# A change to a kernel

A Trainium2 kernel in Tile for eight cores. Each change is traced through the code before it is run; then its result is given, and at the end why.

## The inputs

From the reference program:

~~~python
kernel_name = 'mk_seq_postln_d1_jaxref_r4_0c1eed'
~~~

The reference program's inputs, by name, type and shape, before any split over the cores:

~~~text
L0_attn_x: bfloat16 [2, 2048, 256]
L0_attn_Wd: bfloat16 [256, 256]
L0_attn_bd: bfloat16 [256]
L0_attn_Wi: bfloat16 [256, 256]
L0_attn_bi: bfloat16 [256]
L0_attn_gamma: bfloat16 [256]
L0_attn_beta: bfloat16 [256]
L0_ffn_Wg: bfloat16 [8, 256]
L0_ffn_routing_bias: bfloat16 [8]
L0_ffn_W1: bfloat16 [8, 682, 256]
L0_ffn_W2: bfloat16 [8, 682, 256]
L0_ffn_W3: bfloat16 [8, 256, 682]
L0_ffn_Ws1: bfloat16 [682, 256]
L0_ffn_Ws2: bfloat16 [682, 256]
L0_ffn_Ws3: bfloat16 [256, 682]
~~~

## The kernel

This version passes the check below.

~~~python
import numpy as np
import concourse.bass as bass
from concourse import mybir
BF = mybir.dt.bfloat16
F32 = mybir.dt.float32
ALU = mybir.AluOpType
ACT = mybir.ActivationFunctionType
X = mybir.AxisListType.X
H = 682
D = 256
REM = H - 640
EPS = 1e-5
C8 = ("core_a", "core_b", "hbm")
GROUPS = [list(range(8))]
def input_shard_spec():
    return {
        "L0_attn_x": ("core_a", ("core_b", "hbm"), None),
        "L0_ffn_W1": (C8, None, None),
        "L0_ffn_W2": (C8, None, None),
        "L0_ffn_W3": (C8, None, None),
    }
SHARED = 8
def _tables():
    import ml_dtypes
    mask = np.zeros((8, 16), dtype=np.float32)
    for p in range(8):
        for r in range(8):
            mask[p, r] = float(r // 4 == p // 4 and r < p)
    mask[:, 8:16] = 1.0 - mask[:, 0:8]
    return mask
def kernel(tc, ins, outs):
    from contextlib import ExitStack
    with ExitStack() as st:
        eng = mybir.EngineType
        st.enter_context(tc.manual_schedule(engines={eng.PE, eng.Activation, eng.DVE, eng.Pool, eng.SP}))
        _body(tc, ins, outs, st)
def _body(tc, ins, outs, st):
    nc = tc.nc
    x = ins["L0_attn_x"]
    out = outs[0]
    mask_np = _tables()
    mask_d = nc.inline_tensor(mask_np, name="k_mask")
    sb = st.enter_context(tc.sbuf_pool(name="sb", bufs=1))
    wk = st.enter_context(tc.sbuf_pool(name="wk", bufs=4))
    ps = st.enter_context(tc.psum_pool(name="ps", bufs=4))
    pm_ = st.enter_context(tc.psum_pool(name="pm", bufs=2))
    py = st.enter_context(tc.psum_pool(name="py", bufs=2))
    ident = sb.tile([128, 128], BF, name="ident")
    wT = sb.tile([9, 512], BF, name="wT")
    dr = st.enter_context(tc.tile_pool(name="dr", bufs=1, space=bass.MemoryType.DRAM))
    wT_d = dr.tile([9, 512], BF, name="wT_d")
    wB = sb.tile([128, 3, 512], BF, name="wB")
    wX = sb.tile([128, 2, 128], BF, name="wX")
    mask = sb.tile([128, 16], F32, name="mask")
    xrow = sb.tile([128, 4, D], BF, name="xrow")
    wd = sb.tile([128, 2, D], BF, name="wd")
    wi = sb.tile([128, 2, D], BF, name="wi")
    bd = sb.tile([128, 2], BF, name="bd")
    bi = sb.tile([128, D], BF, name="bi")
    rb = sb.tile([128, 8], BF, name="rb")
    gam = sb.tile([128, D], BF, name="gam")
    bet = sb.tile([128, D], BF, name="bet")
    wgn = sb.tile([8, D], BF, name="wgn")
    wgT = sb.tile([128, 2, 8], BF, name="wgT")
    w1s = sb.tile([128, 6, D], BF, name="w1s")
    w2s = sb.tile([128, 6, D], BF, name="w2s")
    w3s = sb.tile([128, 2, H], BF, name="w3s")
    w1o = sb.tile([128, 6, D], BF, name="w1o")
    w2o = sb.tile([128, 6, D], BF, name="w2o")
    w3o = sb.tile([128, 2, H], BF, name="w3o")
    stage = sb.tile([128, 5, 768], BF, name="stage")
    stage_s = sb.tile([128, 5, 768], BF, name="stage_s")
    stage_r = sb.tile([128, 6, REM], BF, name="stage_r")
    recv = [sb.tile([128, 8, 768], BF, name=f"recv{c}") for c in range(5)]
    recv_r = sb.tile([128, 9, 6, REM], BF, name="recv_r")
    wrem = sb.tile([128, 6, 384], BF, name="wrem")
    warm = sb.tile([128, 512], BF, name="warm")
    cs = sb.tile([128, 4], F32, name="cs")
    crecv = sb.tile([128, 8, 4], F32, name="crecv")
    w3rem = sb.tile([126, 3, D], BF, name="w3rem")
    orow = sb.tile([128, 4, D], BF, name="orow")
    obuf = [sb.tile([128, 8, D], BF, name=f"obuf{i}") for i in range(4)]
    zero = sb.tile([128, 512], F32, name="zero")
    def load(q, dst, src):
        q.dma_start(out=dst, in_=src)
    def rows(a):
        return a[0:640, :].rearrange("(t p) d -> p t d", p=128)
    def bcast(a):
        return a.unsqueeze(0).to_broadcast([128, D])
    own = [ins["L0_ffn_W1"][0], ins["L0_ffn_W2"][0], ins["L0_ffn_W3"][0]]
    shr = [ins["L0_ffn_Ws1"][:, :], ins["L0_ffn_Ws2"][:, :], ins["L0_ffn_Ws3"][:, :]]
    nc.vector.memset(bi[:], 0.0)
    nc.vector.memset(warm[:], 1.0)
    xv = x[0].rearrange("(t p) d -> p t d", p=128)
    load(nc.sync, xrow[:, 0:2, :], xv[:, 0:2, :])
    load(nc.scalar, xrow[:, 2:4, :], xv[:, 2:4, :])
    nc.scalar.preload_act_table(ACT.Sigmoid)
    load(nc.sync, wd[:], ins["L0_attn_Wd"][:].rearrange("(k p) e -> p k e", p=128))
    load(nc.sync, wi[:], ins["L0_attn_Wi"][:].rearrange("(k p) e -> p k e", p=128))
    load(nc.scalar, bd[:], ins["L0_attn_bd"][:].rearrange("(k p) -> p k", p=128))
    load(nc.sync, w1o[:, 0:5, :], rows(own[0]))
    load(nc.sync, w2o[:, 0:5, :], rows(own[1]))
    load(nc.sync, w3o[:], own[2].rearrange("(k p) h -> p k h", p=128))
    load(nc.sync, w1s[:, 0:5, :], rows(shr[0]))
    load(nc.sync, w2s[:, 0:5, :], rows(shr[1]))
    pid = nc.sync.partition_id()
    load(nc.sync, mask[:], mask_d[bass.ds(pid, 1), :].to_broadcast([128, 16]))
    load(nc.sync, wgn[:], ins["L0_ffn_Wg"][:, :])
    load(nc.sync, gam[:], bcast(ins["L0_attn_gamma"][:]))
    load(nc.sync, bet[:], bcast(ins["L0_attn_beta"][:]))
    load(nc.sync, rb[:], ins["L0_ffn_routing_bias"][:].unsqueeze(0).to_broadcast([128, 8]))
    def late_loads():
        load(nc.sync, w3s[:], shr[2].rearrange("(k p) h -> p k h", p=128))
        for w, a in ((w1o, own[0]), (w2o, own[1]), (w1s, shr[0]), (w2s, shr[1])):
            load(nc.sync, w[0:REM, 5, :], a[640:H, :])
    nc.gpsimd.memset(ident[:], 1.0)
    nc.gpsimd.affine_select(
        ident[:], ident[:], pattern=[[-1, 128]], compare_op=ALU.is_equal, fill=0.0, base=0, channel_multiplier=1
    )
    load(nc.gpsimd, bi[0:1, :], ins["L0_attn_bi"][:].unsqueeze(0))
    nc.gpsimd.memset(zero[:], 0.0)
    nc.gpsimd.memset(wrem[:, :, 378:384], 0.0)
    for w in (w1o, w2o, w1s, w2s):
        nc.vector.memset(w[:, 5, :], 0.0)
    pq = [sb.tile([128, 2, 192], F32, name=f"pq{i}") for i in range(2)]
    for v in pq:
        nc.gpsimd.memset(v[:, :, 0:64], 1.0)
    nhalf = sb.tile([128, 1], F32, name="nhalf")
    nc.vector.memset(nhalf[:], -0.5)
    eps_t = sb.tile([128, 1], F32, name="eps_t")
    nc.vector.memset(eps_t[:], EPS)
    cc = st.enter_context(
        tc.collective(
            replica_groups=GROUPS,
            shared_outs=[
                crecv[:],
                *[r[:] for r in recv],
                recv_r[:, 0:8],
                *[o[:] for o in obuf],
            ],
            sems=12,
        )
    )
    s_carry, s_w, s_r, s_o = cc.sems[0], cc.sems[1:6], cc.sems[6:7], cc.sems[7:12]
    def warm_up(n):
        pw = pm_.tile([128, 512], F32, name="pwarm", tag="m")
        for _ in range(n):
            nc.tensor.matmul(pw[:], warm[:, 0:128], warm[:], start=True, stop=True)
    warm_up(3)
    xT = sb.tile([128, 2, 512], BF, name="xT")
    xpt = [ps.tile([128, 2, 256], BF, name="pt", tag="h") for _ in range(2)]
    pd = [py.tile([128, 2, 256], F32, name="pd", tag="y") for _ in range(2)]
    bdf = sb.tile([128, 2], F32, name="bdf")
    dec = sb.tile([128, 2, 512], F32, name="dec")
    hl = sb.tile([128, 2, 512], BF, name="hl")
    pp = sb.tile([128, 2, 512], BF, name="pp")
    for h in range(2):
        for k in range(2):
            for i in range(2):
                nc.tensor.transpose(
                    xpt[h][:, k, i * 128 : (i + 1) * 128], xrow[:, 2 * h + i, k * 128 : (k + 1) * 128], ident[:]
                )
        for k in range(2):
            nc.vector.tensor_copy(xT[:, k, 256 * h : 256 * h + 256], xpt[h][:, k, :])
    xb = sb.tile([128, 4, D], F32, name="xb")
    for t in (0, 2):
        nc.scalar.mul(xb[:, t : t + 2, :], xrow[:, t : t + 2, :], 2.0)
    nc.scalar.copy(bdf[:], bd[:])
    def proj(w, p, m, h, start):
        for k in range(2):
            nc.tensor.matmul(
                p,
                w[:, k, m * 128 : (m + 1) * 128],
                xT[:, k, 256 * h : 256 * h + 256],
                start=start and k == 0,
                stop=k == 1,
            )
    pi = {}
    dec2 = sb.tile([128, 2, 256], F32, name="dec2")
    dec4 = sb.tile([128, 2, 192], F32, name="dec4")
    def make_xb(t0):
        v = xb[:, t0 : t0 + 2, :]
        nc.gpsimd.tensor_tensor(v, v, bet[:].unsqueeze(1).to_broadcast([128, 2, D]), ALU.add)
    def halves(h):
        return slice(256 * h, 256 * h + 256)
    def scan(dst, m, h, data, ident_el, op):
        init = ident_el if h == 0 else dst[:, m, 255:256]
        nc.vector.tensor_tensor_scan(dst[:, m, halves(h)], dec[:, m, halves(h)], data, init, ALU.mult, op)
    for h in range(2):
        for m in range(2):
            p = pi[m, h] = ps.tile([128, 512], F32, name="pi", tag="h")[:, 0:256]
            proj(wd, pd[m][:, h, :], m, h, True)
            nc.scalar.activation(dec[:, m, halves(h)], pd[m][:, h, :], ACT.Sigmoid, bias=bdf[:, m : m + 1])
            nc.tensor.matmul(p, bi[:, m * 128 : (m + 1) * 128], warm[:, 0:256], start=True, stop=False)
            proj(wi, p, m, h, False)
            scan(hl, m, h, p, 0.0, ALU.add)
            d = dec[:, m, halves(h)]
            whole = (m, h) == (0, 1)
            d2 = dec4[:, 0, 64:192] if whole else dec2[:, m, 128 * h : 128 * h + 128]
            nc.gpsimd.tensor_tensor(d2, d[:, 0:128], d[:, 128:256], ALU.mult)
            if not whole:
                nc.gpsimd.tensor_tensor(dec4[:, m, 64 * h : 64 * h + 64], d2[:, 0:64], d2[:, 64:128], ALU.mult)
    def transpose_rem(w1, w2, w3, dst):
        pt = pm_.tile([128, 4, REM], F32, name="pwr", tag="m")
        for i, w in enumerate((w1, w2)):
            for k in range(2):
                nc.tensor.matmul(
                    pt[:, 2 * i + k, :], w[:, 5, k * 128 : (k + 1) * 128], ident[:, 0:REM],
                    start=(i == 0 and k == 0), stop=True, skip_group_check=True,
                )
        nc.scalar.copy(dst[:, 0:4, :], pt[:])
        nc.scalar.copy(dst[:, 4:6, :], w3[:, :, 640:H])
    def transpose_w12(c, w1, w2, pt):
        for i, w in enumerate((w1, w2)):
            for k in range(2):
                nc.tensor.transpose(
                    pt[:, (2 * i + k) * 128 : (2 * i + k + 1) * 128], w[:, c, k * 128 : (k + 1) * 128], ident[:]
                )
    def transpose_w3(c, w3, pt):
        for k in range(2):
            nc.tensor.transpose(pt[:, k * 128 : (k + 1) * 128], w3[:, k, c * 128 : (c + 1) * 128], ident[:])
    pw = {}
    def transpose_own(c):
        pw[c] = ps.tile([128, 768], BF, name="pw", tag="h")
        transpose_w12(c, w1o, w2o, pw[c])
        transpose_w3(c, w3o, pw[c][:, 512:768])
    def stage_own(c, a=0, b=768):
        nc.scalar.copy(stage[:, c, a:b], pw[c][:, a:b])
    def transpose_shared(c):
        pt = pm_.tile([128, 512], BF, name="pws", tag="m")
        transpose_w12(c, w1s, w2s, pt)
        nc.scalar.copy(stage_s[:, c, 0:512], pt[:])
    def transpose_shared_w3(c0, c1, copy, pool=(ps, "h")):
        pt = pool[0].tile([128, c1 - c0, 256], BF, name="pws3", tag=pool[1])
        for c in range(c0, c1):
            transpose_w3(c, w3s, pt[:, c - c0, :])
        copy(stage_s[:, c0:c1, 512:768], pt[:])
    transpose_own(0)
    stage_own(0)
    nc.gpsimd.tensor_copy(cs[:, 2:4], hl[:, :, 511])
    for m, n in ((0, 192), (1, 128)):
        nc.vector.tensor_reduce(cs[:, m : m + 1], dec4[:, m, 0:n], X, ALU.mult)
    inc = cc.remote_dma_broadcast_einops(
        crecv[:], cs[:], remote_sem=s_carry, repeat="R p f -> S p R f"
    )
    cc.wait_inc(s_carry, inc, acquire=[crecv[:]])
    nc.gpsimd.tensor_copy(w3s[0:1, 0, 0:4], cs[0:1, :])
    late_loads()
    def scan_pp(m, a, b):
        init = 1.0 if a == 0 else pp[:, m, a - 1 : a]
        nc.vector.tensor_tensor_scan(pp[:, m, a:b], dec[:, m, a:b], zero[:, a:b], init, ALU.mult, ALU.add)
    scan_pp(0, 0, 256)
    scan_pp(1, 0, 256)
    scan_pp(0, 256, 384)
    def send_chunk(c):
        inc = cc.remote_dma_broadcast_einops(recv[c][:], stage[:, c, :], remote_sem=s_w[c], repeat="R p f -> S p R f")
        cc.wait_inc(s_w[c], inc, acquire=[recv[c][:]])
    send_chunk(0)
    def step(i, a, dst):
        nc.gpsimd.tensor_tensor(dst, a[:, :, 64:192], a[:, :, 64 - 2**i : 192 - 2**i], ALU.mult)
    nc.gpsimd.tensor_copy(pq[1][:, :, 64:65], dec[:, :, 384:385])
    nc.gpsimd.tensor_tensor(pq[1][:, :, 65:192], dec[:, :, 385:512], dec[:, :, 384:511], ALU.mult)
    for i in range(1, 6):
        step(i, pq[i % 2], pq[1 - i % 2][:, :, 64:192])
        if i == 1:
            make_xb(0)
    nc.scalar.preload_act_table(ACT.Abs_reciprocal_sqrt)
    transpose_own(1)
    stage_own(1)
    send_chunk(1)
    def send_rem():
        inc = cc.remote_dma_broadcast_einops(
            recv_r[:, 0:8].rearrange("p r j f -> p r (j f)"),
            stage_r[:].rearrange("p j f -> p (j f)"),
            remote_sem=s_r[0],
            repeat="R p f -> S p R f",
        )
        cc.wait_inc(s_r[0], inc, acquire=[recv_r[:, 0:8]])
    pst = [py.tile([128, 2, D], F32, name="pst", tag="y") for _ in range(2)]
    def states(t, src, rhs, first, last):
        for m in range(2):
            nc.tensor.matmul(
                pst[t // 2][:, t % 2, m * 128 : (m + 1) * 128],
                src[:, m, t * 128 : (t + 1) * 128],
                rhs[m],
                start=(first and t % 2 == 0 and m == 0),
                stop=last,
                skip_group_check=True,
            )
    for t in range(4):
        states(t, hl, [ident[:], ident[:]], True, False)
    warm_up(4)
    pg = pm_.tile([128, 2, 8], BF, name="pg", tag="m")
    for k in range(2):
        nc.tensor.transpose(pg[:, k, :], wgn[:, k * 128 : (k + 1) * 128], ident[0:8, 0:8])
    nc.scalar.copy(wgT[:], pg[:])
    transpose_own(2)
    stage_own(2)
    send_chunk(2)
    transpose_own(3)
    transpose_shared(0)
    transpose_shared(1)
    pmk = sb.tile([128, 8, 2], F32, name="pmk")
    hm = sb.tile([128, 8, 2], F32, name="hm")
    mb, mi = (mask[:, i : i + 8].unsqueeze(2).to_broadcast([128, 8, 2]) for i in (0, 8))
    nc.vector.tensor_tensor(pmk[:], crecv[:, :, 0:2], mi, ALU.max)
    nc.vector.tensor_tensor(hm[:], crecv[:, :, 2:4], mb, ALU.mult)
    car = sb.tile([128, 2, 8], F32, name="car")
    for m in range(2):
        nc.vector.tensor_tensor_scan(car[:, m, :], pmk[:, :, m], hm[:, :, m], 0.0, ALU.mult, ALU.add)
    dcar = [sb.tile([128, 128], BF, name=f"dcar{m}") for m in range(2)]
    for m in range(2):
        nc.vector.tensor_scalar(dcar[m][:], ident[:], car[:, m, 7:8], None, ALU.mult)
    def carried(t):
        states(t, pp, [dcar[0][:], dcar[1][:]], False, True)
    carried(0)
    scan_pp(1, 256, 384)
    f = pp[:, :, 383:384].to_broadcast([128, 2, 64])
    nc.gpsimd.tensor_tensor(pq[0][:, :, 64:128], pq[0][:, :, 64:128], f, ALU.mult)
    step(6, pq[0], pp[:, :, 384:512])
    make_xb(2)
    def make_wrem():
        nc.gpsimd.tensor_copy(
            wrem[:, :, 0:378].rearrange("p j (e f) -> p j e f", e=9), recv_r[:].rearrange("p e j f -> p j e f")
        )
    x1 = [sb.tile([128, D], BF, name=f"x1_{t}") for t in range(4)]
    x1T = [sb.tile([128, 2, 128], BF, name=f"x1T{t}") for t in range(4)]
    S = [dict() for _ in range(4)]
    def stats(src):
        stt = wk.tile([128, 6], F32, name="stt")
        mv = wk.tile([128, 2], F32, name="mv", bufs=8)
        nc.vector.bn_stats(stt[:], src)
        nc.vector.bn_aggr(mv[:], stt[:])
        return mv
    def rstd(mv, eng):
        rs = wk.tile([128, 1], F32, name="rs", bufs=8)
        eng.tensor_scalar(rs[:], mv[:, 1:2], EPS, None, ALU.add)
        nc.gpsimd.tensor_tensor(rs[:], rs[:], nhalf[:], ALU.pow)
        return rs
    def rstd_act(mv):
        rs = wk.tile([128, 1], F32, name="rs", bufs=8)
        nc.scalar.activation(rs[:], mv[:, 1:2], ACT.Abs_reciprocal_sqrt, bias=eps_t[:])
        return rs
    def neg_mean(mv, rs, eng):
        nm = wk.tile([128, 1], F32, name="nm", bufs=8)
        eng.tensor_scalar(nm[:], mv[:, 0:1], -1.0, None, ALU.mult)
        eng.tensor_tensor(nm[:], nm[:], rs[:], ALU.mult)
        return nm
    def pst_of(t):
        return pst[t // 2][:, t % 2, :]
    def stats_a(key, t, src):
        stt = wk.tile([128, 6], F32, name="stt")
        nc.vector.bn_stats(stt[:], src)
        S[t][key] = stt
    def stats_b(key, t):
        mv = wk.tile([128, 2], F32, name="mv", bufs=8)
        nc.vector.bn_aggr(mv[:], S[t][key][:])
        S[t][key] = mv
    def stats_c(key, t, eng=nc.vector):
        mv = S[t][key]
        S[t][key] = mv, (rstd_act(mv) if eng == "act" else rstd(mv, eng))
    def lnBa(t):
        stats_a("st1", t, pst_of(t))
    def lnBb(t):
        stats_b("st1", t)
    def lnBc(t, eng=nc.vector):
        stats_c("st1", t, eng)
    def lnEa(t):
        stats_a("st2", t, S[t]["r1"][:])
    def lnEb(t):
        stats_b("st2", t)
    def lnEc(t, eng=nc.vector):
        stats_c("st2", t, eng)
    def lnC(t):
        t1 = wk.tile([128, D], F32, name="t1")
        nc.vector.scalar_tensor_tensor(t1[:], pst_of(t), S[t]["st1"][0][:, 0:1], gam[:], ALU.subtract, ALU.mult)
        S[t]["t1"] = t1
    def lnD(t):
        r1 = wk.tile([128, D], F32, name="r1")
        nc.vector.scalar_tensor_tensor(r1[:], S[t]["t1"][:], S[t]["st1"][1][:], xb[:, t, :], ALU.mult, ALU.add)
        S[t]["r1"] = r1
    def lnBbcN(t):
        mv = wk.tile([128, 2, 2], F32, name="mv2")
        rs = wk.tile([128, 2], F32, name="rs2")
        nm = wk.tile([128, 2], F32, name="nm2")
        for i in range(2):
            nc.vector.bn_aggr(mv[:, i, :], S[t + i]["st1"][:])
        nc.gpsimd.tensor_scalar(rs[:], mv[:, :, 1], EPS, None, ALU.add)
        nc.gpsimd.tensor_tensor(rs[:], rs[:], nhalf[:].to_broadcast([128, 2]), ALU.pow)
        nc.gpsimd.tensor_scalar(nm[:], mv[:, :, 0], -1.0, None, ALU.mult)
        nc.gpsimd.tensor_tensor(nm[:], nm[:], rs[:], ALU.mult)
        for i in range(2):
            S[t + i]["rs1"], S[t + i]["nm1"] = rs[:, i : i + 1], nm[:, i : i + 1]
    def lnCD(t):
        rs, nm = S[t]["rs1"], S[t]["nm1"]
        r1 = wk.tile([128, D], F32, name="r1")
        nc.scalar.activation(r1[:], pst_of(t), ACT.Identity, bias=nm, scale=rs)
        S[t]["r1"] = r1
    def lnCD2(t):
        r1 = S[t]["r1"]
        nc.gpsimd.tensor_tensor(r1[:], r1[:], gam[:], ALU.mult)
        nc.gpsimd.tensor_tensor(r1[:], r1[:], xb[:, t, :], ALU.add)
    def lnE(t, eng=nc.vector):
        mv = stats(S[t]["r1"][:])
        S[t]["st2"] = mv, rstd(mv, eng)
    def lnF(t):
        mv, rs = S[t]["st2"]
        nc.vector.tensor_scalar(x1[t][:], S[t]["r1"][:], mv[:, 0:1], rs[:], ALU.subtract, ALU.mult)
    def lnEcN(t):
        lnEc(t, nc.gpsimd)
        S[t]["nm2"] = neg_mean(*S[t]["st2"], nc.gpsimd)
    def lnF_act(t):
        rs, nm = S[t]["st2"][1], S[t]["nm2"]
        nc.scalar.activation(x1[t][:], S[t]["r1"][:], ACT.Identity, bias=nm[:], scale=rs[:])
    def lnG(t):
        pxt = pm_.tile([128, 2, 128], BF, name="pxt", tag="m")
        for k in range(2):
            nc.tensor.transpose(pxt[:, k, :], x1[t][:, k * 128 : (k + 1) * 128], ident[:])
        S[t]["pxt"] = pxt
    def lnH(t, copy=nc.scalar.copy):
        copy(x1T[t][:], S[t]["pxt"][:])
    def lnFGH_halves(t, mid):
        mv, rs = S[t]["st2"]
        c = [slice(k * 128, k * 128 + 128) for k in range(2)]
        for k in range(2):
            nc.vector.tensor_scalar(
                x1[t][:, c[k]], S[t]["r1"][:, c[k]], mv[:, 0:1], rs[:], ALU.subtract, ALU.mult
            )
        mid()
        for k in range(2):
            pxt = pm_.tile([128, 128], BF, name="pxh", tag="m")
            nc.tensor.transpose(pxt[:], x1[t][:, c[k]], ident[:])
            nc.vector.tensor_copy(x1T[t][:, k, :], pxt[:])
    w8 = sb.tile([128, 4, 8], F32, name="w8")
    R = [None] * 4
    def router0(t0, n):
        r = {}
        pgate = pm_.tile([128, n, 8], F32, name="pgate", tag="m")
        for i in range(n):
            for k in range(2):
                nc.tensor.matmul(
                    pgate[:, i, :], x1T[t0 + i][:, k, :], wgT[:, k, :], start=(i == 0 and k == 0), stop=(k == 1),
                    skip_group_check=True,
                )
        r["gs"] = wk.tile([128, n, 8], F32, name="gs")
        nc.vector.tensor_tensor(r["gs"][:], pgate[:], rb[:].unsqueeze(1).to_broadcast([128, n, 8]), ALU.add)
        for nm, sh, dt in (("mx", 8, F32), ("msk", 8, F32), ("ex", 8, F32), ("den", 8, F32), ("sm", 1, F32), ("w9", 9, BF)):
            r[nm] = wk.tile([128, n, sh], dt, name=nm)
        nc.gpsimd.memset(r["w9"][:, :, 8:9], 1.0)
        R[t0] = r
    def router_ops(t0, n):
        r = R[t0]
        gs, mx, msk, ex, den, sm = (r[k] for k in ("gs", "mx", "msk", "ex", "den", "sm"))
        wt = w8[:, t0 : t0 + n, :]
        def bc(v):
            return v.to_broadcast([128, n, 8])
        V = nc.vector
        return [
            lambda: [V.max(mx[:, i, :], gs[:, i, :]) for i in range(n)],
            lambda: V.tensor_tensor(msk[:], gs[:], bc(mx[:, :, 3:4]), ALU.is_ge),
            lambda: V.tensor_tensor(gs[:], gs[:], bc(mx[:, :, 0:1]), ALU.subtract),
            lambda: nc.scalar.activation(ex[:], gs[:], ACT.Tanh, scale=0.5),
            lambda: V.tensor_scalar(den[:], ex[:], -1.0, 1.0, ALU.mult, ALU.add),
            lambda: V.reciprocal(den[:], den[:]),
            lambda: V.scalar_tensor_tensor(ex[:], ex[:], 1.0, den[:], ALU.add, ALU.mult),
            lambda: V.tensor_tensor(ex[:], ex[:], msk[:], ALU.mult),
            lambda: V.tensor_reduce(sm[:, :, 0], ex[:], X, ALU.add),
            lambda: V.reciprocal(sm[:], sm[:]),
            lambda: V.tensor_tensor(wt, ex[:], bc(sm[:]), ALU.mult),
            lambda: nc.gpsimd.tensor_copy(r["w9"][:, :, 0:8], wt),
        ]
    def router3(t0, n):
        pwt = pm_.tile([9, n * 128], BF, name="pwt", tag="m")
        for i in range(n):
            nc.tensor.transpose(pwt[:, i * 128 : (i + 1) * 128], R[t0]["w9"][:, i, :], ident[:])
        nc.scalar.copy(wT[:, t0 * 128 : (t0 + n) * 128], pwt[:])
    def make_wB():
        load(nc.sync, wT_d[:], wT[:])
        for e in range(9):
            load(nc.sync, wB[42 * (e % 3) : 42 * (e % 3 + 1), e // 3, :], wT_d[e : e + 1, :].to_broadcast([42, 512]))
        for i in range(2):
            load(nc.sync, wX[:, i, :], wT_d[6 + i : 7 + i, 384:512].to_broadcast([128, 128]))
    xw = [sb.tile([128, 2, 128], BF, name=f"xw{i}") for i in range(2)]
    def make_xw():
        for i in range(2):
            w = wX[:, i, :].unsqueeze(1).to_broadcast([128, 2, 128])
            nc.gpsimd.tensor_tensor(xw[i][:], x1T[3][:], w, ALU.mult)
    def make_w3rem():
        p3 = pm_.tile([126, 3, D], BF, name="p3", tag="m")
        for i in range(3):
            for k in range(2):
                nc.tensor.transpose(
                    p3[:, i, k * 128 : (k + 1) * 128], wrem[:, 4 + k, 126 * i : 126 * (i + 1)], ident[:]
                )
        nc.scalar.copy(w3rem[:], p3[:])
    acc = [sb.tile([128, D], F32, name=f"acc{t}") for t in range(4)]
    accp = sb.tile([128, D], F32, name="accp")
    ycur = [None]
    def lhs(c, e, j):
        if c == 5:
            return wrem[:, j, 126 * e : 126 * e + 128]
        if e == SHARED:
            return stage_s[:, c, j * 128 : (j + 1) * 128]
        return recv[c][:, e, j * 128 : (j + 1) * 128]
    def up_mm(g, mid={}, pool=(ps, "h")):
        t, tiles = g
        n = 128 * len(tiles)
        hh = [pool[0].tile([128, 512], F32, name=f"{pool[1]}h{i}", tag=pool[1]) for i in range(2)]
        for i in range(2):
            for k in range(2):
                for q, (c, e, _, _) in enumerate(tiles):
                    nc.tensor.matmul(
                        hh[i][:, q * 128 : (q + 1) * 128],
                        lhs(c, e, 2 * i + k),
                        xw[e - 6][:, k, :] if (t, i) == (3, 1) and e in (6, 7) else x1T[t][:, k, :],
                        start=(q == 0 and k == 0),
                        stop=(k == 1),
                        skip_group_check=True,
                    )
                if (i, k) in mid:
                    mid[i, k]()
        return hh
    def up(g, mid={}, pool=(ps, "h"), hh=None):
        t, tiles = g
        n = 128 * len(tiles)
        hh = hh or up_mm(g, mid, pool)
        s = wk.tile([128, 512], BF, name="s")
        nc.scalar.activation(s[:, 0:n], hh[0][:, 0:n], ACT.Silu)
        a = wk.tile([128, 512], BF, name="a", bufs=10)
        nc.vector.tensor_tensor(a[:, 0:n], hh[1][:, 0:n], s[:, 0:n], ALU.mult)
        if tiles[-1][0] == 5:
            q = [tl[0] for tl in tiles].index(5)
            v = a[:, q * 128 : n].rearrange("p (i f) -> p i f", i=3)
            nc.vector.tensor_tensor(v, v, wB[:, :, t * 128 : (t + 1) * 128], ALU.mult)
        return a
    def combine(t, e, y):
        if e == "fin":
            return
        if isinstance(e, tuple):
            e, first = e
            tmp = accp if first else wk.tile([128, D], F32, name="tmp")
            nc.scalar.activation(tmp[:], y, ACT.Copy, scale=w8[:, t, e : e + 1])
            if not first:
                nc.gpsimd.tensor_tensor(accp[:], accp[:], tmp[:], ALU.add)
        elif e == "init":
            nc.vector.tensor_tensor(acc[t][:], y, x1[t][:], ALU.add)
        elif e == "add":
            nc.vector.tensor_tensor(acc[t][:], y, acc[t][:], ALU.add)
        else:
            nc.vector.scalar_tensor_tensor(acc[t][:], y, w8[:, t, e : e + 1], acc[t][:], ALU.mult, ALU.add)
    def down(g, a):
        t, tiles = g
        for q, (c, e, first, last) in enumerate(tiles):
            n = 126 if c == 5 else 128
            if first:
                ycur[0] = py.tile([128, 512], F32, name="y", tag="y")
            y = ycur[0][:, 0:D]
            if c == 5:
                rhs = w3rem[:, e, :]
            elif e == SHARED:
                rhs = stage_s[:, c, 512:768]
            else:
                rhs = recv[c][:, e, 512:768]
            nc.tensor.matmul(y, a[0:n, q * 128 : (q + 1) * 128], rhs, start=first, stop=last not in (None, "fin"))
            if last is not None:
                combine(t, last, y)
    def unit(tiles, key):
        return [(c, e, i == 0, key if i == len(tiles) - 1 else None) for i, (c, e) in enumerate(tiles)]
    def fours(t, tiles):
        assert len(tiles) % 4 == 0
        return [(t, tiles[i : i + 4]) for i in range(0, len(tiles), 4)]
    S4 = unit([(c, SHARED) for c in range(4)], "init")
    SR = unit([(4, SHARED), (5, 0), (5, 1), (5, 2)], "add")
    def experts(chunks):
        return [x for e in range(8) for x in unit([(c, e) for c in chunks], e)]
    hi = sb.tile([128, D], BF, name="hi")
    lo = sb.tile([128, D], BF, name="lo")
    def split_acc():
        nc.gpsimd.tensor_copy(hi[:], acc[3][:])
        nc.gpsimd.tensor_tensor(lo[:], acc[3][:], hi[:], ALU.subtract)
    def add_acc(v):
        nc.tensor.matmul(ycur[0][:, 0:D], ident[:], v[:], start=False, stop=v is lo)
    def total(t):
        return ycur[0][:, 0:D] if t == 3 else acc[t][:]
    def fin1(t, eng=nc.gpsimd):
        mv = stats(total(t))
        S[t]["st3"] = mv, (rstd_act(mv) if eng == "act" else rstd(mv, eng))
    ov = out[:, :, :].rearrange("b s d -> (b s) d").rearrange("(r t p) d -> t p r d", r=8, t=4, p=128)
    def fin2(t, parts=1):
        mv, rs = S[t]["st3"]
        if t == 3:
            rb3 = rs[:].to_broadcast([128, D])
            nc.vector.scalar_tensor_tensor(orow[:, t, :], total(t), mv[:, 0:1], rb3, ALU.subtract, ALU.mult)
            return
        nc.vector.tensor_scalar(orow[:, t, :], total(t), mv[:, 0:1], rs[:], ALU.subtract, ALU.mult)
        cc.remote_dma_broadcast_einops(obuf[t][:], orow[:, t, :], remote_sem=s_o[0], repeat="R p f -> S p R f")
    def write_first():
        cc.wait_inc(s_o[0], 48, acquire=[o[:] for o in obuf[0:3]])
        for t in range(3):
            n = 64 if t == 2 else 128
            for h in range(0, 128, n):
                p = slice(h, h + n)
                nc.sync.dma_start(out=ov[t][p], in_=obuf[t][p])
    def write_last(parts):
        t = 3
        for q in range(parts):
            p = slice(q * 128 // parts, (q + 1) * 128 // parts)
            inc = cc.remote_dma_broadcast_einops(
                obuf[t][p], orow[p, t, :], remote_sem=s_o[1 + q], repeat="R p f -> S p R f"
            )
            cc.wait_inc(s_o[1 + q], inc, acquire=[obuf[t][p]])
            nc.sync.dma_start(out=ov[t][p], in_=obuf[t][p])
    hooks = {}
    def at(i, f, *a):
        hooks.setdefault(i, []).append((f, a))
    def s4(t):
        return [(t, S4)]
    def sr(t):
        return [(t, SR)]
    lnBa(0)
    lnBb(0)
    lnBc(0, "act")
    lnC(0)
    transpose_shared(2)
    transpose_shared(3)
    stage_own(3, 0, 512)
    transpose_own(4)
    carried(1)
    warm_up(3)
    carried(2)
    lnD(0)
    lnEa(0)
    lnEb(0)
    lnEc(0, "act")
    lnBa(1)
    stage_own(3, 512)
    send_chunk(3)
    stage_own(4)
    def lnB1():
        lnBb(1)
        lnBc(1, "act")
        nc.scalar.preload_act_table(ACT.Silu)
    lnFGH_halves(0, lnB1)
    lnC(1)
    lnD(1)
    lnEa(1)
    hh0 = up_mm(s4(0)[0], {(0, 0): lambda: router0(0, 1)})
    carried(3)
    r0 = router_ops(0, 1)
    lnEb(1)
    r0[0]()
    lnEc(1)
    LO, HI = (0, 1, 2, 3), (4, 5, 6, 7)
    def q4(c, es):
        return (0, [(c, e, False, None) for e in es])
    groups = [
        *s4(0), q4(0, LO), q4(0, HI), *s4(1), q4(1, LO), q4(1, HI), q4(2, HI), q4(2, LO),
        *s4(2), q4(3, LO), *s4(3), q4(4, LO), q4(3, HI), q4(4, HI),
    ]
    acts = {}
    NQ = len(groups)
    def down_unit(e, chunks, pool=None):
        if e >= 4 and pool is not None or (e, chunks) in ((3, T3), (7, T2), (1, P2)):
            y = pm_.tile([128, 512], F32, name="ym", tag="m")[:, 0:D]
        else:
            y = py.tile([128, 512], F32, name="y", tag="y")[:, 0:D]
        for i, c in enumerate(chunks):
            a = acts[c, e // 4]
            q = e % 4
            nc.tensor.matmul(
                y, a[:, q * 128 : (q + 1) * 128], recv[c][:, e, 512:768], start=i == 0, stop=i == len(chunks) - 1
            )
        combine(0, e if pool is None else (e, pool), y)
    def up_q(i):
        t, tiles = groups[i]
        a = up(groups[i], mids.get(i, {}), hh=hh0 if i == 0 else None)
        if tiles[0][1] == SHARED:
            acts["s", t] = groups[i], a
        else:
            acts[tiles[0][0], tiles[0][1] // 4] = a
    def down_s(t):
        down(*acts["s", t])
    P2, P3 = (0, 1), (0, 1, 2)
    T2, T3 = (3, 4), (2, 3, 4)
    downs = {
        2: [(down_s, 0)],
        5: [(down_s, 1), (down_unit, 0, P2)],
        6: [(down_unit, 1, P2), (lnEa, 3), (down_unit, 2, P2), (lnEb, 3), (lnEcN, 3)],
        7: [(down_unit, 3, P2)],
        8: [(down_unit, 4, P3), (down_unit, 5, P3, True)],
        9: [(down_s, 2), (down_unit, 6, P3)],
        10: [(down_unit, 7, P3, False)],
        11: [(down_s, 3)],
        12: [(down_unit, 0, T3), (down_unit, 1, T3, False)],
        13: [(down_unit, 2, T3), (down_unit, 3, T3, False)],
        14: [(down_unit, 4, T2), (down_unit, 5, T2, False), (down_unit, 6, T2)],
        15: [(down_unit, 7, T2)],
    }
    mids = {2: {(0, 1): lambda: (lnG(1), lnH(1))}, 7: {(0, 1): lambda: (lnG(2), lnH(2))}, 9: {(0, 1): lambda: (lnG(3), lnH(3))}}
    up_q(0)
    r0[1]()
    r0[2]()
    lnF(1)
    lnBa(2)
    transpose_shared_w3(0, 2, nc.scalar.copy)
    transpose_shared_w3(2, 4, nc.scalar.copy, (pm_, "m"))
    r0[3]()
    lnBa(3)
    lnBbcN(2)
    up_q(1)
    for f in r0[4:7]:
        f()
    def more():
        for f in r0[7:9]:
            f()
    def more2():
        for f in r0[9:]:
            f()
    def late_rem():
        transpose_rem(w1o, w2o, w3o, stage_r)
        transpose_rem(w1s, w2s, w3s, recv_r[:, SHARED])
    at(2, more)
    at(3, lnCD, 2)
    at(3, lnCD2, 2)
    at(3, lnCD, 3)
    at(3, send_chunk, 4)
    at(3, more2)
    at(4, transpose_shared, 4)
    at(4, lnEa, 2)
    at(4, lnEb, 2)
    at(4, lnEcN, 2)
    at(5, lnCD2, 3)
    at(6, lnF_act, 2)
    at(5, transpose_shared_w3, 4, 5, nc.scalar.copy, (pm_, "m"))
    at(8, lnF_act, 3)
    at(9, late_rem)
    at(9, send_rem)
    at(10, router0, 1, 3)
    for i in range(6):
        at(10 + i, lambda i=i: [f() for f in router_ops(1, 3)[2 * i : 2 * i + 2]])
    at(16, router3, 0, 1)
    at(16, router3, 1, 3)
    at(16, make_wB)
    at(11, nc.gpsimd.memset, wB[:], 0.0)
    at(30, make_xw)
    at(13, make_wrem)
    at(len(groups) + 4, lambda: nc.gpsimd.tensor_tensor(acc[0][:], acc[0][:], accp[:], ALU.add))
    for t in range(1, 4):
        n = len(groups)
        at(n + 1 + 5 * (t == 2), fin1, t - 1) if t > 1 else None
        at(n + 2 + 5 * (t == 2), fin2, t - 1) if t > 1 else None
        at(n + 3, write_first) if t == 3 else None
        if t == 2:
            groups += sr(2) + sr(3)
        tiles = experts(range(5))
        if t == 3:
            tiles[30:] = unit([(c, e) for e in (6, 7) for c in range(5)], "fin")
        groups += fours(t, tiles)
        if t == 3:
            _, last = groups.pop()
            groups += [(t, last[:2]), (t, last[2:3]), (t, last[3:])]
        if t == 1:
            at(len(groups) - 1, make_w3rem)
            groups += sr(0) + sr(1)
            at(len(groups) + 3, fin1, 0)
            at(len(groups) + 4, fin2, 0)
    pend = []
    for i, g in enumerate(groups):
        if i < 2:
            continue
        if i < NQ:
            up_q(i)
        else:
            pend.append((g, up(g, pool=(pm_, "m") if i == len(groups) - 1 else (ps, "h"))))
        for f, a in hooks.get(i, []):
            f(*a)
        for f, *a in downs.get(i, []):
            f(*a)
        if len(pend) > 1 and i < len(groups) - 3:
            down(*pend.pop(0))
        if i == len(groups) - 4:
            split_acc()
    down(*pend.pop(0))
    down(*pend.pop(0))
    add_acc(hi)
    down(*pend.pop(0))
    nc.scalar.preload_act_table(ACT.Abs_reciprocal_sqrt)
    down(*pend.pop(0))
    add_acc(lo)
    fin1(3, "act")
    fin2(3)
    write_last(4)
~~~

## The check

Each version is built for the chip and then run in the instruction-level simulator with its race detector on. The run must end, and the outputs must be finite and agree with the reference within bounds. A version can fail by a data race, a semaphore race, a deadlock, NaN or inf, wrong values, a read of memory that it has not written, or a refusal by the build. The simulator fills memory that was never written with NaN and refuses most reads of bytes that still belong to an earlier tile. Tile gives a tile its slot at its first write; tiles of one tag take their slots in the order in which the code first writes them, while other ready work may be reordered; a deadlock over slots is found when the kernel is built.

## Change 1, to the kernel above

~~~diff
--- before.py
+++ after.py
@@ -70,10 +70,12 @@
     w3o = sb.tile([128, 2, H], BF, name="w3o")
     stage = sb.tile([128, 5, 768], BF, name="stage")
     stage_s = sb.tile([128, 5, 768], BF, name="stage_s")
-    stage_r = sb.tile([128, 6, REM], BF, name="stage_r")
+    stage_r = sb.tile([128, 4, REM], BF, name="stage_r")
+    stage_r3 = sb.tile([REM, D], BF, name="stage_r3")
+    recv_r3 = sb.tile([REM, 8, D], BF, name="recv_r3")
     recv = [sb.tile([128, 8, 768], BF, name=f"recv{c}") for c in range(5)]
-    recv_r = sb.tile([128, 9, 6, REM], BF, name="recv_r")
-    wrem = sb.tile([128, 6, 384], BF, name="wrem")
+    recv_r = sb.tile([128, 9, 4, REM], BF, name="recv_r")
+    wrem = sb.tile([128, 4, 384], BF, name="wrem")
     warm = sb.tile([128, 512], BF, name="warm")
     cs = sb.tile([128, 4], F32, name="cs")
     crecv = sb.tile([128, 8, 4], F32, name="crecv")
@@ -136,6 +138,7 @@
                 crecv[:],
                 *[r[:] for r in recv],
                 recv_r[:, 0:8],
+                recv_r3[:],
                 *[o[:] for o in obuf],
             ],
             sems=12,
@@ -200,7 +203,7 @@
             nc.gpsimd.tensor_tensor(d2, d[:, 0:128], d[:, 128:256], ALU.mult)
             if not whole:
                 nc.gpsimd.tensor_tensor(dec4[:, m, 64 * h : 64 * h + 64], d2[:, 0:64], d2[:, 64:128], ALU.mult)
-    def transpose_rem(w1, w2, w3, dst):
+    def transpose_rem(w1, w2, dst):
         pt = pm_.tile([128, 4, REM], F32, name="pwr", tag="m")
         for i, w in enumerate((w1, w2)):
             for k in range(2):
@@ -208,8 +211,7 @@
                     pt[:, 2 * i + k, :], w[:, 5, k * 128 : (k + 1) * 128], ident[:, 0:REM],
                     start=(i == 0 and k == 0), stop=True, skip_group_check=True,
                 )
-        nc.scalar.copy(dst[:, 0:4, :], pt[:])
-        nc.scalar.copy(dst[:, 4:6, :], w3[:, :, 640:H])
+        nc.scalar.copy(dst[:], pt[:])
     def transpose_w12(c, w1, w2, pt):
         for i, w in enumerate((w1, w2)):
             for k in range(2):
@@ -275,7 +277,10 @@
             remote_sem=s_r[0],
             repeat="R p f -> S p R f",
         )
-        cc.wait_inc(s_r[0], inc, acquire=[recv_r[:, 0:8]])
+        inc += cc.remote_dma_broadcast_einops(
+            recv_r3[:], stage_r3[:], remote_sem=s_r[0], repeat="R p f -> S p R f"
+        )
+        cc.wait_inc(s_r[0], inc, acquire=[recv_r[:, 0:8], recv_r3[:]])
     pst = [py.tile([128, 2, D], F32, name="pst", tag="y") for _ in range(2)]
     def states(t, src, rhs, first, last):
         for m in range(2):
@@ -485,14 +490,15 @@
         for i in range(2):
             w = wX[:, i, :].unsqueeze(1).to_broadcast([128, 2, 128])
             nc.gpsimd.tensor_tensor(xw[i][:], x1T[3][:], w, ALU.mult)
+    def load_rem3():
+        nc.gpsimd.tensor_copy(stage_r3[0:1, 0:4], recv[4][0:1, 7, 0:4])
+        nc.gpsimd.tensor_copy(w3rem[64:126, 2, 0:4], recv[4][64:126, 7, 0:4])
+        for dst, a in ((stage_r3[:], own[2]), (w3rem[84:126, 2, :], shr[2])):
+            load(nc.sync, dst, a[:, 640:H].rearrange("d h -> h d"))
     def make_w3rem():
-        p3 = pm_.tile([126, 3, D], BF, name="p3", tag="m")
         for i in range(3):
-            for k in range(2):
-                nc.tensor.transpose(
-                    p3[:, i, k * 128 : (k + 1) * 128], wrem[:, 4 + k, 126 * i : 126 * (i + 1)], ident[:]
-                )
-        nc.scalar.copy(w3rem[:], p3[:])
+            n = 2 if i == 2 else 3
+            load(nc.sync, w3rem[42 * i : 42 * i + 42, 0:n, :], recv_r3[:, i::3, :])
     acc = [sb.tile([128, D], F32, name=f"acc{t}") for t in range(4)]
     accp = sb.tile([128, D], F32, name="accp")
     ycur = [None]
@@ -717,8 +723,8 @@
         for f in r0[9:]:
             f()
     def late_rem():
-        transpose_rem(w1o, w2o, w3o, stage_r)
-        transpose_rem(w1s, w2s, w3s, recv_r[:, SHARED])
+        transpose_rem(w1o, w2o, stage_r)
+        transpose_rem(w1s, w2s, recv_r[:, SHARED])
     at(2, more)
     at(3, lnCD, 2)
     at(3, lnCD2, 2)
@@ -734,7 +740,8 @@
     at(5, transpose_shared_w3, 4, 5, nc.scalar.copy, (pm_, "m"))
     at(8, lnF_act, 3)
     at(9, late_rem)
-    at(9, send_rem)
+    at(16, load_rem3)
+    at(28, send_rem)
     at(10, router0, 1, 3)
     for i in range(6):
         at(10 + i, lambda i=i: [f() for f in router_ops(1, 3)[2 * i : 2 * i + 2]])
@@ -743,7 +750,7 @@
     at(16, make_wB)
     at(11, nc.gpsimd.memset, wB[:], 0.0)
     at(30, make_xw)
-    at(13, make_wrem)
+    at(29, make_wrem)
     at(len(groups) + 4, lambda: nc.gpsimd.tensor_tensor(acc[0][:], acc[0][:], accp[:], ALU.add))
     for t in range(1, 4):
         n = len(groups)
@@ -760,7 +767,7 @@
             _, last = groups.pop()
             groups += [(t, last[:2]), (t, last[2:3]), (t, last[3:])]
         if t == 1:
-            at(len(groups) - 1, make_w3rem)
+            at(31, make_w3rem)
             groups += sr(0) + sr(1)
             at(len(groups) + 3, fin1, 0)
             at(len(groups) + 4, fin2, 0)
~~~

### Trace

1. The hunks, in order.
 - Tiles: `stage_r` goes from 6 to 4 blocks of 42. `stage_r3` [42, 256] and `recv_r3` [42, 8, 256] are new. `recv_r` becomes [128, 9, 4, 42] and `wrem` [128, 4, 384].
 - `shared_outs` gains `recv_r3[:]`.
 - `transpose_rem` loses its `w3` argument and the copy into blocks 4:6.
 - `send_rem` gains a second broadcast on `s_r[0]`, with `inc +=`, and acquires `recv_r3`.
 - `load_rem3` is new: two Pool copies and two SP DMAs into `stage_r3` and `w3rem`.
 - `make_w3rem` becomes three SP DMAs. Its `p3` PSUM tile (tag "m") and its ScalarE copy go.
 - Hooks: `load_rem3` at 16; `send_rem` from 9 to 28; `make_wrem` from 13 to 29; `make_w3rem` from `len(groups) - 1` to 31.

2. Space. Removed per partition: 168 B (`stage_r`), 1512 B (`recv_r`), 1536 B (`wrem`). Added: 512 B and 4096 B. Net growth is 1392 B. The large `sb` and `wk` tiles add up to roughly 202,000 B against about 212,992 usable, so the margin is well over 5 KiB. This closes.

3. Does the new layout of `w3rem` match the old one? The old code put expert e at partitions 42·(e%3), slot e//3, because it transposed `126 * i : 126 * (i + 1)`. The new `recv_r3[:, i::3, :]` gives experts 0, 3, 6 for i=0; 1, 4, 7 for i=1; and 2, 5 for i=2 (n=2). The shared expert 8 goes to `w3rem[84:126, 2, :]`. The values are W3[d, 640+h] at [h, d], which is what `"d h -> h d"` gives from the [256, 682] source. `make_wB` uses the same placement. The layout is right.

4. `load_rem3` operands. The Pool copies start at partitions 0 and 64, on SBUF only, which suits GpSimd. Each SP DMA moves 42×256 elements of 2 bytes with a strided source, so one descriptor per element: 10752. With 42 partitions k is 14, so 768 per engine, far below the limit of 65,535 which the Trainium skill states for HWDGE. It is slow but legal. The copy into `w3rem[64:126, 2, 0:4]` overlaps the later loads of rows 42:84 and 84:126. Those are overlapping writes to one tile, which the dependency tracking orders.

5. Can the Pool copies deadlock on `recv[4]`? `send_chunk(4)` is at hook 3 and its wait comes before hook 16. The SP loads wait on Pool, and Pool waits on `recv[4]`, whose senders need nothing from hook 16. No cycle appears.

6. `send_rem` on one semaphore. `fin2` issues three broadcasts on `s_o[0]` and `write_first` waits for 48, so each is worth 16 and `inc` is a number; the sum here is 32. The wait is for the full total of both broadcasts, so no partial mix can satisfy it. `acquire` covers both destinations. This closes.

7. `late_rem` at hook 9. `dst[:]` is [128, 4, 42] in both calls, matching `pt` [128, 4, 42]. `make_wrem` then maps [128, 9, 4, 42] to `p j e f` with j=4, matching `wrem[:, :, 0:378]`. `lhs` asks for j = 0..3 only. Shapes close.

8. Hook numbers against group numbers: does each reader come after its writer? The initial `groups` list is s4(0), two q4, s4(1), four q4, s4(2), q4, s4(3), three q4. That is 14 entries, indices 0..13, and `NQ` is 14.
 - t=1: `experts(range(5))` has 40 tiles, `fours` makes 10 groups, indices 14..23, so `len(groups)` is 24. The old `make_w3rem` hook was therefore 23.
 - Still t=1: `groups += sr(0) + sr(1)` takes indices 24 and 25.
 - t=2: `n` is 26, and `groups += sr(2) + sr(3)` takes indices 26 and 27. The experts of t=2 begin at 28.

9. Who reads the remainder tiles? `SR = unit([(4, SHARED), (5, 0), (5, 1), (5, 2)], "add")`. At i=24 the loop calls `up(g, ...)` on (0, SR) before that trip's hooks. In `up_mm`, with i=0 and k=0, q=0 reads `stage_s`. Then q=1 calls `lhs(5, 0, 0)`, which returns `wrem[:, 0, 0:128]`.

10. Who has written `wrem[:, 0, 0:128]` by then? Its only writers are `nc.gpsimd.memset(wrem[:, :, 378:384], 0.0)`, columns 378..383, and `make_wrem`, columns 0..377. The latter is now `at(29, make_wrem)`. Trip 29 is issued five trips after trip 24.

11. Could the scheduler move the write ahead of the read? The kernel runs under `manual_schedule` for all five engines. Dependencies follow the traced order, so the write at 29 becomes a write-after-read behind the matmuls of 24..27. Nothing makes the matmul wait for it. `make_wrem` also needs `recv_r[:, 0:8]`, which arrives only through `send_rem` at 28. The read therefore precedes the write on every schedule.

12. Were these bytes filled by some other tile? `wrem` lies in `sb`, with `bufs=1` and its own name, and the pool lives for the whole body. Nothing else owns the slot, so columns 0:128 are unwritten, and NaN in the simulator.

13. The down side is late as well. With `pend`, group 24 goes through `down` at i=25, reading `w3rem[:, e, :]` for e=0..2. By then only the Pool strip and the shared block (rows 84:126, slot 2) are written; `make_w3rem` is at 31. All four SR groups (24..27) are down by i=28. So `w3rem` has the same fault, met after that of `wrem`.

14. Remaining check: `wB` is memset at 11 and loaded at 16, before 24. The removed `p3` tile only frees a turn of tag "m", and its consumer copy went with it. Neither adds a fault.

15. Weighing. The layout, the semaphore sum, the operands and the space all hold. The fault is the order of the hooks: 28, 29 and 31 fit a plan in which the SR groups come later, yet this diff leaves them at 24..27. The first thing met is the PE matmul at i=24 reading columns of `wrem` that nothing has written, certain on every schedule. If it were let through, NaN would follow in the PSUM tile of tag "h", but the read itself is the earlier event. The forecast is a read of never-written memory.

Verdict before the run: it reads memory that it has not written, or goes out of bounds (chance of passing: 3 in 100).

### Result

The version read memory that it had not written, or went out of bounds.

~~~text
concourse.bass_interp.WorkerFailure: Worker process crashed during simulation: 1 (exit code 1), 2 (exit code 1), 3 (exit code 1), 4 (exit code 1), 5 (exit code 1), 6 (exit code 1), 7 (exit code 1), 8 (exit code 1)
Worker 1 raised RuntimeError: Attempt to read data for sbuf tensor wrem_146 (id: 38) accessed memory that's uninitialized
(The other workers' errors are in this exception's `raised`, and on stderr.)
~~~

## Trying a fix

Steps 8 to 13 found this fault. The message names `wrem`, which group 24 reads through `lhs(5, 0, 0)` while `make_wrem` stands at 29; `make_w3rem` at 31 is late for the down step at 25. Moving three hooks before 24 keeps the group order.

~~~diff
--- before.py
+++ after.py
@@ -742,5 +742,5 @@
     at(9, late_rem)
     at(16, load_rem3)
-    at(28, send_rem)
+    at(20, send_rem)
     at(10, router0, 1, 3)
     for i in range(6):
@@ -751,5 +751,5 @@
     at(11, nc.gpsimd.memset, wB[:], 0.0)
     at(30, make_xw)
-    at(29, make_wrem)
+    at(22, make_wrem)
     at(len(groups) + 4, lambda: nc.gpsimd.tensor_tensor(acc[0][:], acc[0][:], accp[:], ALU.add))
     for t in range(1, 4):
@@ -768,5 +768,5 @@
             groups += [(t, last[:2]), (t, last[2:3]), (t, last[3:])]
         if t == 1:
-            at(31, make_w3rem)
+            at(23, make_w3rem)
             groups += sr(0) + sr(1)
             at(len(groups) + 3, fin1, 0)
~~~

`stage_r` and `stage_r3` are filled at 9 and 16, sent at 20, and unpacked at 22 and 23, before group 24 reads `wrem` and trip 25 reads `w3rem`. The SP loads of 16 precede those of 23, so no queue cycle appears. Counts and space stay as they were. What remains is a fault hidden so far in the 42-partition broadcast or the transposing loads, which is less likely than a pass. Chance of passing: 82 in 100.

The patched version passed the check.

The run confirms that the three moved hooks suffice: no read of unwritten bytes is left, and the 42-partition broadcast and the transposing loads pass the check. The patched version was not run on a chip. The patch cures the fault. It gives up the late places 28, 29 and 31. The other place to mend is the `groups` list, with the `sr` entries moved behind those hooks; the `fin1` and `fin2` hooks that read the sums of tiles 0 and 1 (from 29 on) would then have to move behind the `sr` entries too. That was not run. No run tested a hook alone.

## Why change 1 failed

The deciding rule comes from the code and the checker: for most reads, a buffer must be written, in program order, before its first reader, since a later write only waits for that read. Before the change, `send_rem` at 9, `make_wrem` at 13 and `make_w3rem` at 23 all stood ahead of the first remainder group.

A chip would be harmed too (not run): by the code, the remainder terms would be computed before the gathered weights were in `wrem` and `w3rem`.

The trace in hindsight. Steps 8 to 11 decided it, and they hold. The SBUF growth recounts to 4608 - 3216 = 1392 B, and the descriptors to 10752 / 14 = 768 per engine. Step 13's second fault stands in the code; the first run stopped before it could show it, and the patched version mends it as well. Its pass settles for the checker the doubts on layout, the summed wait on `s_r[0]`, the Pool operands and space, since those lines are unchanged there.

To carry over. When a change moves numbered hooks, compute the trip that first reads each buffer, and check that the gather, the repack and the load are all issued before that read. Here a trip's `up` is issued before its hooks, so what `up` reads needs a smaller hook number. The `down` at the end of a trip is issued after its hooks, so what it reads may be written by a hook of the same trip.
